# A change to a kernel

A Trainium2 kernel in raw Bass. Each change is traced through the code before it is run; then its result is given, and at the end why.

## The inputs

From the reference program:

~~~python
kernel_name = 'mk_vit_tower_d2_tok_img768_r4_ec25e6'
~~~

The reference program's inputs, by name, type and shape:

~~~text
x: float32 [16, 3, 96, 96]
L0_tok_ln1_g: float32 [768]
L0_tok_ln1_b: float32 [768]
L0_tok_W: float32 [768, 192]
L0_tok_b: float32 [192]
L0_tok_ln2_g: float32 [192]
L0_tok_ln2_b: float32 [192]
L0_tok_cls_token: float32 [192]
L0_tok_pos_embed: float32 [1, 37, 192]
L0_attn_log_slope: float32 [12]
L0_attn_Wq: float32 [192, 192]
L0_attn_Wk: float32 [192, 192]
L0_attn_Wv: float32 [192, 192]
L0_attn_Wo: float32 [192, 192]
L0_attn_Wg1: float32 [192, 16]
L0_attn_Wg2: float32 [16, 192]
L0_attn_ln_w: float32 [192]
L0_attn_ln_b: float32 [192]
L0_ffn_norm1_w: float32 [192]
L0_ffn_w_qkv: float32 [192, 1152]
L0_ffn_w_out: float32 [768, 192]
L0_ffn_norm2_w: float32 [192]
L0_ffn_w_router: float32 [192, 16]
L0_ffn_w_gate_up: float32 [16, 192, 768]
L0_ffn_w_down: float32 [16, 384, 192]
L1_attn_w_qkv: float32 [576, 192]
L1_attn_g_qkv: float32 [192]
L1_attn_w_proj: float32 [192, 192]
L1_attn_g_proj: float32 [192]
L1_ffn_gate_weight: float32 [8, 192]
L1_ffn_gate_bias: float32 [8]
L1_ffn_w1: float32 [8, 128, 192]
L1_ffn_w2: float32 [8, 192, 128]
L1_ffn_w3: float32 [8, 128, 192]
L1_ffn_sw1: float32 [128, 192]
L1_ffn_sw2: float32 [192, 128]
L1_ffn_sw3: float32 [128, 192]
~~~

## The kernel

This version passes the check below. Parts that the changes do not touch are left out, as marked.

~~~python
from contextlib import ExitStack
import numpy as np
import concourse.bass as bass
from concourse import mybir
ALU = mybir.AluOpType
ACT = mybir.ActivationFunctionType
AX = mybir.AxisListType
F32 = mybir.dt.float32
BF16 = mybir.dt.bfloat16
U32 = mybir.dt.uint32
IMAGES = 16
PATCHES = 36
# ... lines 13 to 15 left out
TILES = -(-IMAGES // PER_TILE)
GROUP = 3
GROUPS = TILES // GROUP
COLS = GROUP * ROWS
# ... lines 20 to 76 left out
def vit_tower(nc, consts, patches, patch_cols, w_patch, ln1_gb, rows_e, pos_rows, cls_rows, slopes, wqk1, wv1, wo1, wg1, wg2,
              norm_wide, wqk2, wv2, wout2, wrouter0, w_gate_up, w_down, w_tern, g_tern, w_gate1, gate_bias,
              w13, w2, out):
    with ExitStack() as ctx:
        S = Semaphores(nc, ctx)
# ... lines 82 to 234 left out
        dq_wide = [part(area, at, 128, "i h s", i=GROUP * PER_TILE, h=3, s=SEQ)
# ... lines 236 to 246 left out
        def by_tile(slot, width=E, rows=ROWS):
            return slot[:].rearrange("p b (s x) -> p (b s) x", s=2)[0:rows, 0:GROUP, 0:width]
        def tile_cols(t):
            return slice(t * ROWS, (t + 1) * ROWS)
        def group_tiles(g):
            return range(g * GROUP, (g + 1) * GROUP)
        def gt(g):
            return slice(g * GROUP, (g + 1) * GROUP)
        def gcols(g, n=COLS):
            return slice(g * COLS, g * COLS + n)
        def on_tiles(ap, n=GROUP):
# ... lines 258 to 262 left out
        def take(pe, key, *freed_by):
            n = ring["uses"] % RING
            for s, value in ring["freed"][n]:
                pe.wait_ge(S[s], value)
            ring["freed"][n] = list(freed_by)
            ring["uses"] += 1
            slot_of[key] = psum[n]
            return psum[n]
# ... lines 271 to 278 left out
        WHOLE = [min(GROUP, TOKENS // ROWS - g * GROUP) for g in range(GROUPS)]
# ... lines 280 to 288 left out
        def _(pe):
            mm, tr = nc.tensor.matmul, nc.tensor.transpose
            def busy(bank, products):
                for _ in range(products):
                    mm(bank, ident_bf[:], on_tiles(ident_bf[:], 4), start=True, stop=True)
            def rows_to_columns(src, g, key, ready, *freed_by):
                slot = take(pe, key, *freed_by)
# ... lines 296 to 302 left out
            def project_rows(lhs, w, g, key, ready, *freed_by):
                slot = take(pe, key, *freed_by)
# ... lines 305 to 309 left out
            def project_split(lhs, w, g, key, ready, *freed_by):
                slot = take(pe, key, *freed_by)
# ... lines 312 to 315 left out
                for i, side in ((0, half(0)), (2, half(1)), (1, half(0))):
                    last = mm(tiles[:, i, :], lhs[side, 1, tile_cols(g * GROUP + i)], w[side, 1, :], start=False, stop=True,
# ... lines 318 to 321 left out
            slot = take(pe, "embed_rows", ("bias_rows_ready", 1))
# ... lines 323 to 330 left out
            for g in range(GROUPS):
                pe.wait_ge(S[f"patch_cols{g}"], 16)
                slot = take(pe, ("embed", g), ("embed_biased", g + 1))
                for i in range(GROUP):
# ... lines 335 to 341 left out
            for g in range(GROUPS):
                pe.wait_ge(S["x_normed"], g + 1)
                rows_to_columns(xn, g, ("x0_t", g), "x_turned", ("x_t_ready", 2 * g + 2))
                slot = take(pe, ("g1", g), ("g1_copied", g + 1))
# ... lines 346 to 350 left out
                for m in range(3):
                    slot = take(pe, ("qk1", g, m), ("qk1_silu", 3 * g + m + 1))
# ... lines 353 to 360 left out
                gates = [take(pe, ("gate1", g, u), ("gate1_tanh", 2 * g + u + 1)) for u in range(2)]
# ... lines 362 to 367 left out
            def energies(t):
                for jp in range(2):
                    slot = take(pe, ("energy", t, jp), ("energy_decayed", 2 * t + jp + 1))
# ... lines 371 to 376 left out
            def decay_values(t):
                slot = take(pe, ("decay_out", t), ("o1_gated", t + 1))
# ... lines 379 to 387 left out
            def project_out1(g):
                pe.wait_ge(S["o1_gated"], 3 * g + 3)
                slot = take(pe, ("attn1", g), ("attn1_normed", g + 1))
# ... lines 391 to 395 left out
            for t in range(TILES):
                pe.wait_ge(S["qk1_silu"], 3 * (t // GROUP) + 3)
                if t == GROUP + 1:
# ... lines 399 to 404 left out
            def project_qk2(g, u):
                n = 4 * g + u
                slot = take(pe, ("qk2", g, u), ("qk2_raw", n + 1))
# ... lines 408 to 416 left out
            def swap_qk2(g, u):
                n = 4 * g + u
                pe.wait_ge(S["qk2_raw"], n + 1)
                slot = take(pe, ("swap", g, u), ("qk2_sin", n + 1))
# ... lines 421 to 437 left out
            def masked_scores2(t):
                slot = take(pe, ("score2", t), ("below_max2", t + 1))
# ... lines 440 to 459 left out
            def turn_probs2(t):
                rows = images_of(t) * SEQ
                slot = take(pe, ("probs_t2", t), ("probs_t2", t + 1))
                busy(slot[:, 1, :], 3)
# ... lines 464 to 467 left out
            def attend2(t):
                rows = images_of(t) * SEQ
                pe.wait_ge(S["probs_t2"], t + 1)
                slot = take(pe, ("attend2", t), ("o2_t_ready", t + 1))
# ... lines 472 to 482 left out
            def project_out2(t):
                pe.wait_ge(S["o2_t_ready"], t + 1)
                slot = take(pe, ("attn2", t), ("hh_ready", t + 1))
# ... lines 486 to 490 left out
            for t in range(TILES):
                pe.wait_ge(S["qk2_rotated"], 4 * (t // GROUP) + 4)
                masked_scores2(t)
                if t >= 3:
                    pe.wait_ge(S["v2_copied"], (t - 3) // GROUP + 1)
# ... lines 496 to 514 left out
            def turn_probs3(t):
                rows = images_of(t) * SEQ
                slot = take(pe, ("probs_t3", t), ("probs_t3", t + 1))
                busy(slot[:, 1, :], 3)
                pe.wait_ge(S["probs"], 2 * TILES + t + 1)
                for q in range(4):
                    last = tr(slot[0:rows, 0, q * ROWS:(q + 1) * ROWS], p3[:, t % PB, q, 0:rows], ident[0:ROWS, 0:ROWS])
                last.then_inc(S["probs_turned"], 1)
# ... lines 523 to 532 left out
            def take_up(n):
                return [take(pe, ("ff", n, side), ("ff_hidden" if side else "ff_silu", n + 1)) for side in range(2)]
# ... lines 535 to 540 left out
            def feed_down(n, down, pieces, hidden_after):
                for g in range(GROUPS):
                    slot = take(pe, ("down", n, g), ("ff_added", GROUPS * n + g + 1))
# ... lines 544 to 551 left out
            slot = take(pe, "ranks", ("ranks_used", 1))
# ... lines 553 to 559 left out
            slot = take(pe, "slot_ids", ("slots_ready", 1))
# ... lines 561 to 568 left out
            slot = take(pe, "tern_sum", ("tern_mean_ready", 1))
            mm(slot[:, 0, 0:2], ones[0:KH, :], tern_abs[:], start=True, stop=True).then_inc(S["tern_sum_done"], 1)
            def run_blocks(when):
                blocks = STAGES[when]
                def turn_block(n):
                    pe.wait_ge(S[f"block_in{n % XB}"], 16 * (n // XB + 1))
                    slot = take(pe, (when, "turned", n), ("block_columns", n + 1))
                    for c in range(2):
                        last = tr(slot[:, 0, c * BLOCK:(c + 1) * BLOCK], xb[:, n % XB, c * 128:(c + 1) * 128], ident)
                    last.then_inc(S["block_turned"], 1)
                def block_up(n):
                    pe.wait_ge(S["block_columns"], n + 1)
                    pe.wait_ge(S[f"block_up_loaded{n % HELD}"], 16 * (n // HELD + 1))
                    slot = take(pe, (when, "up", n), ("block_hidden", n + 1))
                    for m in range(FF0 // 128):
                        for side in range(2):
                            at = side * FF0 + m * 128
                            mm(slot[:, side, m * BLOCK:(m + 1) * BLOCK], up_wide[n % HELD][:, at:at + 128],
                               xb_t[:, n % 2, 0, :], start=(m == 0), stop=False, skip_group_check=True)
                    for m in range(FF0 // 128):
                        for side in range(2):
                            half = slice(KT * side, KT * side + KT)
                            last = mm(slot[:, side, m * BLOCK:(m + 1) * BLOCK],
                                      up_tall[n % HELD][half, m * 128:(m + 1) * 128], xb_t[half, n % 2, 1, :],
                                      start=False, stop=True, skip_group_check=True)
                            if m == FF0 // 128 - 1:
                                last.then_inc(S["block_up"], 1)
                def block_down(n):
                    pe.wait_ge(S["block_hidden"], n + 1)
                    pe.wait_ge(S[f"block_down_loaded{n % HELD}"], 16 * (n // HELD + 1))
                    slot = take(pe, (when, "down", n), ("block_out", n + 1))
                    for c in range(3):
                        last = mm(slot[:, 0, 0:E], hid_t[:, n % 2, c, :], down_w[n % HELD][:, c, :],
                                  start=(c == 0), stop=(c == 2))
                    last.then_inc(S["block_down"], 1)
                turn_block(blocks.start)
                for n in range(blocks.start, blocks.stop + 1):
                    if n + 1 < blocks.stop:
                        turn_block(n + 1)
                    if n < blocks.stop:
                        block_up(n)
                    if n > blocks.start:
                        block_down(n - 1)
                pe.wait_ge(S["block_out"], blocks.stop)
                ring["freed"] = [[] for _ in range(RING)]
            pe.wait_ge(S["slots_ready"], 1)
            late = late_needed(pe)
            run_blocks("first")
# ... lines 617 to 624 stand in the diff
                        last = tr(view[0:KH, c, i * 112:i * 112 + ROWS], q_int[:, t, c * KH:(c + 1) * KH],
                                  ident_bf[0:ROWS, 0:ROWS])
                last.then_inc(S["ints_turned"], 1)
            def project_ints(g):
                turn_ints(g, g)
                slot = take(pe, ("dq", g), ("dq_ready", g + 1))
                for i, t in enumerate(group_tiles(g)):
                    pe.wait_ge(S["diag_ready"], t + 1)
                    last = mm(slot[:, 0, i * ROWS:(i + 1) * ROWS], ones[0:ROWS, :], diag[:, t % 2, :],
                              start=True, stop=True)
                    last.then_inc(S["dq_done"], 1)
                pe.wait_ge(S["tern_ready"], 1)
                pe.wait_ge(S["ints_t_ready"], g + 1)
                cols = live_cols(g)
                for x in range(2):
                    slot = take(pe, ("qk3", g, x), ("qk3_scaled", 2 * g + x + 1))
                    for b in range(2):
                        for c in range(2):
                            at = b * TERN_K + x * 128
                            last = mm(slot[:, b, 0:cols], tern[:, c, at:at + 128], q_int_t[:, c, gcols(g, cols)],
                                      start=(c == 0), stop=(c == 1))
                    last.then_inc(S["qk3_done"], 1)
                project_rows(q_int_t, tern[:, :, TERN_V:TERN_OUT], g, ("v3", g), "v3_done", ("v3_scaled", g + 1))
            def scores3(t):
                slot = take(pe, ("score3", t), ("below_max", t + 1))
                for x in range(2):
                    for i in range(images_of(t)):
                        keys = slice(t * ROWS + i * SEQ, t * ROWS + (i + 1) * SEQ)
                        for b in range(2):
                            last = mm(slot[0:ROWS, b, x * ROWS + i * SEQ:x * ROWS + (i + 1) * SEQ],
                                      q3_wide[half(b), x, t * PER_TILE + i, :], k3[half(b), x, keys], start=True, stop=True)
                last.then_inc(S["score_done"], 1)
            def attend3(t):
                rows = images_of(t) * SEQ
                pe.wait_ge(S["probs_t3"], t + 1)
                slot = take(pe, ("attend3", t), ("o3_columns", t + 1))
                for i in range(images_of(t)):
                    for m in range(3):
                        for j in range(4):
                            head = 4 * m + j
                            triple, q_at = head // 3, head % 3 * SEQ
                            at = (t * PER_TILE + i) * V3 + head * (HD1 + 1)
                            last = mm(slot[32 * j:32 * j + 32, 0, m * ROWS + i * SEQ:m * ROWS + (i + 1) * SEQ],
                                      v3_flat[0:rows, at:at + 32],
                                      pt3[0:rows, t % PB, triple % 2 * 2 + triple // 2, q_at:q_at + SEQ],
                                      start=True, stop=True)
                last.then_inc(S["attended"], 1)
            def turn_back3(t):
                rows = images_of(t) * SEQ
                pe.wait_ge(S["o3_columns"], t + 1)
                slot = take(pe, ("o3_rows", t), ("o3_scaled", t + 1))
# ... lines 676 to 705 stand in the diff
            project_out3(1)
            pe.wait_ge(S["w_ff1_loaded"], 64)
            order = [EXPERTS1] + list(range(EXPERTS1))
            shared = []
            for g in range(GROUPS):
                pe.wait_ge(S["x_normed"], 6 + g + 1)
                rows_to_columns(xn, g, ("x4_t", g), "x_turned", ("x_t_ready", 8 + 2 * g + 2))
                if not shared:
                    shared = take_up(0)
                pe.wait_ge(S["x_t_ready"], 8 + 2 * g + 1)
                up_wide_pass(shared, order[0], g)
                pe.wait_ge(S["x_t_ready"], 8 + 2 * g + 2)
                up_tall_pass(shared, order[0], g)
            for g in range(GROUPS):
                project_split(x_t, wr1_sb, g, ("logits1", g), "logits1_done", ("logits1_sigmoid", g + 1))
            for n in range(1, EXPERTS1 + 2):
                if n <= EXPERTS1:
                    feed_up(n, order[n])
                feed_down(n - 1, w2_sb[:, order[n - 1]].unsqueeze(1), 1, n)
        @block.sync
        def _(sp):
            def load(dst, src, sem):
                sp.dma_start(dst, src).then_inc(S[sem], 16)
            first = CONST_AT["is_patch"][0] + 1
            load(wp_sb[:], w_patch.rearrange("(c p) e -> p c e", p=128), "w_patch_loaded")
            load(ln1_sb[:], ln1_gb, "ln1_loaded")
            load(patch_t[:, 0], patch_cols[0], "patch_cols0")
            for t in group_tiles(0):
                load(patch_all[:, t, :], patches[t], "patch_loaded0")
            load(re_all[:], rows_e, "rows_loaded")
            load(patch_t[:, 1], patch_cols[1], "patch_cols1")
            load(c_sb[:, 0:first], consts[:, 0:first], "ident_loaded")
            load(pos_all, pos_rows, "pos_loaded")
            load(cls_all, cls_rows, "pos_loaded")
            for t in group_tiles(1):
                load(patch_all[:, t, :], patches[t], "patch_loaded1")
            load(c_sb[:, first:], consts[:, first:], "consts_loaded")
            load(slope_all[:], slopes, "slopes_loaded")
            load(wqk1_all[:], wqk1, "w_attn1_loaded")
            load(wv1_sb[:], wv1, "w_attn1_loaded")
            load(wo1_sb[:], wo1, "w_attn1_loaded")
            load(wg1_sb[:], wg1, "w_attn1_loaded")
# ... lines 748 to 785 left out
            for g in range(GROUPS):
                sp.wait_ge(S["x_normed"], 4 + g + 1)
                rows = xs_dram[g * GROUP * PITCH:(g + 1) * GROUP * PITCH, :]
# ... lines 789 to 799 left out
            for g in range(GROUPS):
                for k in range(2):
                    at = k * PADDED + g * GROUP * PITCH
                    load(yg_all[:, k, gt(g), :],
                         ys_dram[at:at + GROUP * PITCH, :].rearrange("(t p) n -> p t n", p=PITCH), f"tokens_back{g}")
            load(w13_all[:], w13, "w_ff1_loaded")
            load(w2_sb[:], w2.rearrange("e p n -> p e n"), "w_ff1_loaded")
            for g in range(GROUPS):
                sp.wait_ge(S["ff_added"], GROUPS * (EXPERTS1 + 1) - (GROUPS - 1 - g))
                for p, q in ((0, 96), (96, ROWS)):
                    sp.dma_start(whole_tiles(g)[p:q], h[3][p:q, g * GROUP:g * GROUP + WHOLE[g], :]).then_inc(S["stored"], 16)
# ... lines 811 to 841 left out
            nc.gpsimd.tensor_copy(before_bf[:], const("before"))
# ... lines 843 to 903 left out
        def _(act):
# ... lines 905 to 966 left out
            def turned_probs3(t):
                act.wait_ge(S["probs_turned"], 2 * TILES + t + 1)
                if t >= PB:
                    act.wait_ge(S["attended"], TILES + t - PB + 1)
                rows = images_of(t) * SEQ
                fn(pt3[0:rows, t % PB].rearrange("p q n -> p (q n)"), slot_of[("probs_t3", t)][0:rows, 0, 0:4 * ROWS],
                   ACT.Copy).then_inc(S["probs_t3"], 1)
# ... lines 974 to 985 left out
                act.wait_ge(S["norm_rstd"], nth(RMS_MOE, g))
                for t in group_tiles(g):
                    last = fn(xr[:, t, E:WIDE], hh[:, t, 128:E], ACT.Copy, scale=rstd[:, RMS_MOE, t:t + 1])
                last.then_inc(S["rows_doubled"], 1)
                columns(("m_t", g), 4 + g + 1, g, m_t, "m_t_ready", norm=1)
            act.wait_ge(S["top0_ready"], 1)
            fn(pair_w[:, 1, :], rt[0][:, :, 0], ACT.Exp).then_inc(S["router_exp"], 1)
            def run_blocks(when):
                blocks = STAGES[when]
                def block_columns(n):
                    act.wait_ge(S["block_turned"], n + 1)
                    if n >= 2:
                        act.wait_ge(S["block_up"], 2 * (n - 1))
                    for c in range(2):
                        last = fn(xb_t[:, n % 2, c, :], slot_of[(when, "turned", n)][:, 0, c * BLOCK:(c + 1) * BLOCK],
                                  ACT.Copy, scale=nwide_sb[:, 1, c:c + 1])
                    last.then_inc(S["block_columns"], 1)
                block_columns(blocks.start)
                for n in blocks:
                    if n + 1 < blocks.stop:
                        block_columns(n + 1)
                    act.wait_ge(S["block_up"], 2 * n + 1)
                    if n >= 2:
                        act.wait_ge(S["block_hidden"], n - 1)
                    fn(sb_silu[:, n % 2, :], slot_of[(when, "up", n)][:, 0, 0:3 * BLOCK],
                       ACT.Silu).then_inc(S["block_silu"], 1)
            act.wait_ge(S["slots_ready"], 1)
            late = late_needed(act)
            run_blocks("first")
            with act.If(late):
                run_blocks("late")
            def silu(n):
                act.wait_ge(S["ff_up"], 2 * n + 1)
                if n >= 2:
                    act.wait_ge(S["ff_hidden"], n - 1)
                for g in range(GROUPS):
                    last = fn(silu_buf[:, n % 2, gcols(g, live_cols(g))], slot_of[("ff", n, 0)][:, g, 0:live_cols(g)],
                              ACT.Silu)
                last.then_inc(S["ff_silu"], 1)
            def int_columns(n, g):
                act.wait_ge(S["ints_turned"], n + 1)
                view = slot_of[("ints_t", n)][:].bitcast(BF16)
                for c in range(2):
# ... lines 1029 to 1035 stand in the diff
                src = slot_of[("dq", g)][:, 0, 0:cols]
                fn(dq[:, gcols(g, cols)], src, ACT.Copy)
                for n in range(3):
# ... lines 1039 to 1044 stand in the diff
                for i, t in enumerate(group_tiles(g)):
                    for n in range(images_of(t)):
                        last = fn(v3[:, t * PER_TILE + n, :, 0:HD1], src[:, i, :].rearrange("p (k d) -> p k d", k=HEADS),
                                  ACT.Copy, scale=v3_scale[:, t, n:n + 1])
                last.then_inc(S["v3_scaled"], 1)
            def columns3(t):
                act.wait_ge(S["attended"], TILES + t + 1)
                if t >= 2:
                    act.wait_ge(S["o3_turned"], t - 1)
                rows = images_of(t) * SEQ
# ... lines 1055 to 1074 stand in the diff
                columns(("x4_t", g), 6 + g + 1, g, x_t, "x_t_ready")
            silu(0)
            for g in range(GROUPS):
                act.wait_ge(S["logits1_done"], g + 1)
                fn(lg[:, gt(g), 0:EXPERTS1], by_tile(slot_of[("logits1", g)], EXPERTS1),
                   ACT.Sigmoid).then_inc(S["logits1_sigmoid"], 1)
            for n in range(1, EXPERTS1 + 1):
                silu(n)
            act.wait_ge(S["ff_added"], GROUPS * (EXPERTS1 + 1))
            rest = out[WHOLE_ROWS:TOKENS, :]
            for p, q in ((0, 32), (32, TOKENS - WHOLE_ROWS)):
                act.dma_start(rest[p:q], h[3][p:q, TILES - 1, :]).then_inc(S["stored"], 16)
        @block.vector
        def _(dve):
            v = nc.vector
            link = {"n": 0}
            def after(ins):
                link["n"] += 1
                ins.then_inc(S["dve_step"], 1)
                dve.wait_ge(S["dve_step"], link["n"])
            def statistics(norm, g, src, square=False, pieces=1, rms=None, plain=True, begun=0):
                width = src.shape[2] // pieces
                for i, t in enumerate(group_tiles(g)):
                    if i < begun:
                        continue
                    for p in range(pieces):
                        last = v.bn_stats(stats[:, t, p, :], src[:, i, p * width:(p + 1) * width])
                after(last)
                for t in group_tiles(g):
                    last = v.bn_aggr(mv[:, norm, t, :], stats[:, t, 0:pieces, :].rearrange("p a b -> p (a b)"))
                after(last)
                if square:
                    after(v.tensor_tensor(vt[:, norm, gt(g)], mv[:, norm, gt(g), 0], mv[:, norm, gt(g), 0], ALU.mult))
                    v.scalar_tensor_tensor(ve[:, norm, gt(g)], vt[:, norm, gt(g)], EPS[norm], mv[:, norm, gt(g), 1],
                                           ALU.add, ALU.add).then_inc(S["norm_var"], 1)
                if rms is not None:
                    v.tensor_scalar(ve[:, rms, gt(g)], mv[:, norm, gt(g), 1], 1.0 + EPS[rms], EPS[norm] * EPS[rms],
                                    ALU.mult, ALU.add).then_inc(S["norm_var"], 1)
                if not square and plain:
                    v.tensor_scalar(ve[:, norm, gt(g)], mv[:, norm, gt(g), 1], EPS[norm], None,
                                    ALU.add).then_inc(S["norm_var"], 1)
            def normalise(norm, g, dst, src, centre=True, rms=None):
# ... lines 1117 to 1130 left out
            dve.wait_ge(S["patch_loaded0"], 16 * GROUP)
# ... lines 1132 to 1138 left out
            for g in range(GROUPS):
                if g:
                    dve.wait_ge(S["patch_loaded1"], 16 * GROUP)
# ... lines 1142 to 1169 left out
            def gated(t):
                dve.wait_ge(S["decay_out_done"], t + 1)
                dve.wait_ge(S["gate1_tanh"], 2 * (t // GROUP) + 2)
# ... lines 1173 to 1200 left out
            for t in range(TILES):
                if t == GROUP + 1:
                    decay_norm_statistics(0)
                decayed(t)
                if t == GROUP + 1:
# ... lines 1206 to 1208 left out
                if t == GROUP + 1:
# ... lines 1210 to 1303 left out
            for t in range(TILES - 4, GROUP):
                out_rows2(t)
            for g in range(GROUPS):
# ... lines 1307 to 1309 left out
                dve.wait_ge(S["hh_ready"], GROUP * (g + 1))
# ... lines 1311 to 1424 left out
            def hidden(n, buffer, piece):
                dve.wait_ge(S["ff_silu"], n + 1)
                dve.wait_ge(S["ff_up"], 2 * n + 2)
                for g in range(GROUPS):
                    cols = gcols(g, live_cols(g))
                    last = v.tensor_tensor(hid[:, buffer, piece, cols], silu_buf[:, n % 2, cols],
                                           slot_of[("ff", n, 1)][:, g, 0:live_cols(g)], ALU.mult)
                last.then_inc(S["ff_hidden"], 1)
            def add_expert(n, dst, weight):
                for g in range(GROUPS):
                    dve.wait_ge(S["ff_down"], GROUPS * n + g + 1)
                    for i, t in enumerate(group_tiles(g)):
                        rows = min(ROWS, TOKENS - t * ROWS)
                        last = v.scalar_tensor_tensor(dst[0:rows, t, :], by_tile(slot_of[("down", n, g)], rows=rows)[:, i, :],
                                                      weight(t, rows), dst[0:rows, t, :], ALU.mult, ALU.add)
                    last.then_inc(S["ff_added"], 1)
            def gained(g, norm, src, gain, centre):
                for i, t in enumerate(group_tiles(g)):
                    if centre:
                        last = v.scalar_tensor_tensor(qa[:, t, :], src[:, i, :], mv[:, norm, t, 0:1], gt_sb[:, gain, :],
                                                      ALU.subtract, ALU.mult)
                    else:
                        last = v.tensor_tensor(qa[:, t, :], src[:, i, :], gt_sb[:, gain, :], ALU.mult)
                after(last)
                return v.tensor_reduce(amax[:, gt(g), 0:1], qa[:, gt(g), :], AX.X, ALU.max, apply_absolute_value=True)
            def quantise(g, n, scale):
                k = n // 2
                after(v.tensor_tensor(amax[:, gt(g), 0], amax[:, gt(g), 0], scale, ALU.mult))
                after(v.tensor_scalar(amax[:, gt(g), 1:2], amax[:, gt(g), 0:1], 1e-5, 1.0 / 127.0, ALU.max, ALU.mult))
                after(v.reciprocal(amax[:, gt(g), 2:3], amax[:, gt(g), 1:2]))
                v.tensor_scalar(amax[:, gt(g), 3:4], amax[:, gt(g), 1:2], tern_mean[0:ROWS, k:k + 1], None, ALU.mult)
                after(v.tensor_tensor(amax[:, gt(g), 2], amax[:, gt(g), 2], scale, ALU.mult))
                for t in group_tiles(g):
                    last = v.tensor_scalar(qb[:, t, :], qa[:, t, :], amax[:, t, 2:3], 127.0, ALU.mult, ALU.min)
                after(last)
                after(v.tensor_scalar(qb[:, gt(g), :], qb[:, gt(g), :], -128.0, MAGIC, ALU.max, ALU.add))
                v.tensor_scalar(q_int[:, gt(g), :], qb[:, gt(g), :], MAGIC, None, ALU.subtract).then_inc(S["quantised"], 1)
            def h2_rows(g):
                dve.wait_ge(S[f"tokens_back{g}"], 32)
                for k in range(2):
                    for t in group_tiles(g):
                        rows = min(ROWS, TOKENS - t * ROWS)
# ... lines 1467 to 1472 stand in the diff
                dve.wait_ge(S["norm_rstd"], nth(RMS_TERN, g))
                quantise(g, g, rstd[:, RMS_TERN, gt(g)])
                after(v.tensor_tensor(v3_scale[:, gt(g), :], along(amax[:, gt(g), 3], PER_TILE),
                                      on_tiles(const("image", ROWS)), ALU.mult))
                v.tensor_copy(v3[:, 9 * g:9 * g + live_cols(g) // SEQ, :, HD1].rearrange("p (t i) h -> p t i h", i=PER_TILE)
                              if g == 0 else v3[:, 9:9 + 6, :, HD1].rearrange("p (t i) h -> p t i h", i=PER_TILE),
                              const("image", ROWS).unsqueeze(1).unsqueeze(3).to_broadcast([ROWS, 3 - g, PER_TILE, HEADS]))
                if g == 1:
                    v.tensor_copy(v3[:, 15, :, HD1], const("image", ROWS)[:, 0:1].to_broadcast([ROWS, HEADS]))
                v.memset(v3_flat[:, IMAGES * V3:], 0.0).then_inc(S["v3_edges"], 1)
                for t in group_tiles(g):
                    if t >= 2:
                        dve.wait_ge(S["dq_done"], t - 1)
                    v.tensor_scalar(diag[:, t % 2, :], ident[0:ROWS, 0:ROWS], amax[:, t, 3:4], None,
                                    ALU.mult).then_inc(S["diag_ready"], 1)
            def queries_and_keys3(g):
                dve.wait_ge(S["dq_ready"], g + 1)
                cols = live_cols(g)
                images = cols // SEQ
                for x in range(2):
                    dve.wait_ge(S["qk3_done"], 2 * g + x + 1)
                    slot = slot_of[("qk3", g, x)]
                    v.tensor_tensor(k3[:, x, gcols(g, cols)], slot[:, 1, 0:cols], dq[:, gcols(g, cols)], ALU.mult)
                    v.tensor_tensor(
                        q3_wide[:, x, 9 * g:9 * g + images].rearrange("p i (h s) -> p i h s", s=SEQ),
                        slot[:, 0, 0:cols].rearrange("p (i s) -> p i s", s=SEQ).unsqueeze(2).to_broadcast(
                            [128, images, 3, SEQ]),
                        dq_wide[g][:, 0:images], ALU.mult).then_inc(S["qk3_scaled"], 1)
            def below_max3(t):
                dve.wait_ge(S["score_done"], 2 * TILES + t + 1)
                if t >= PB:
                    dve.wait_ge(S["probs_turned"], 2 * TILES + t - PB + 1)
                slot = slot_of[("score3", t)][0:ROWS, :, 0:2 * ROWS]
                dst = p3[:, t % PB].rearrange("p q n -> p (q n)")
                if images_of(t) == PER_TILE:
                    groups = 2 * PER_TILE
                    src = slot.rearrange("p b (g k) -> p b g k", k=SEQ)
                    dst = dst.rearrange("p (b g k) -> p b g k", b=2, k=SEQ)
                else:
                    groups = 2
                    src = slot.rearrange("p b (x n) -> p b x n", x=2)[:, :, :, 0:SEQ]
                    dst = dst.rearrange("p (b x n) -> p b x n", b=2, x=2)[:, :, :, 0:SEQ]
                top_neg = nmax[:, t, 0:2 * groups].rearrange("p (b g) -> p b g", b=2)
                after(v.tensor_reduce(top_neg, src, AX.X, ALU.max, negate=True))
                v.tensor_tensor(dst, src, top_neg.unsqueeze(3).to_broadcast([ROWS, 2, groups, SEQ]),
                                ALU.add).then_inc(S["below_max"], 1)
            def scaled3(t):
                dve.wait_ge(S["o3_turned"], t + 1)
                rows = images_of(t) * SEQ
                src = slot_of[("o3_rows", t)][0:rows, 0, 0:384].rearrange("p (i d) -> p i d", d=32)
                after(v.reciprocal(rsum[0:rows, t, :], src[:, :, HD1]))
# ... lines 1524 to 1542 stand in the diff
            def h3_rows(g):
                dve.wait_ge(S["attn3_done"], g + 1)
                src = by_tile(slot_of[("attn3", g)])
                for i, t in enumerate(group_tiles(g)):
                    last = v.scalar_tensor_tensor(h[3][:, t, :], src[:, i, :], amax[:, t, 3:4], h[2][:, t, :],
                                                  ALU.mult, ALU.add)
# ... lines 1549 to 1564 stand in the diff
            hidden(0, 0, 0)
            dve.wait_ge(S["w_ff1_loaded"], 64)
            dve.wait_ge(S["logits1_sigmoid"], 2)
            score = lg[:, :, 0:EXPERTS1]
            after(v.tensor_tensor(rt[0][:, :, 0:8], score, on_tiles(gb_sb[:], TILES), ALU.add))
            pairs = rt[0][:, :, 0:8].rearrange("p t (g e) -> p t g e", e=2)
            after(v.memset(rt[1][:], MASKED))
            after(v.tensor_tensor(rt[1][:, :, 0:4], pairs[:, :, :, 0], pairs[:, :, :, 1], ALU.add))
            def two_largest(values, width, hot):
                for t in range(TILES):
                    last = v.max(top[:, t, :], values[:, t, 0:8])
                after(last)
                for t in range(TILES):
                    last = v.max_index(top_i[:, t, :], top[:, t, :], values[:, t, 0:8])
                after(last)
                after(v.tensor_copy(top_f[:], top_i[:, :, 0:2]))
                numbers = on_tiles(const("iota", ROWS)[:, 0:width], TILES)
                v.tensor_tensor(hot, numbers, along(top_f[:, :, 0], width), ALU.is_equal)
                after(v.tensor_tensor(rt[3][:, :, 0:width], numbers, along(top_f[:, :, 1], width), ALU.is_equal))
                after(v.tensor_tensor(hot, hot, rt[3][:, :, 0:width], ALU.add))
            two_largest(rt[1][:], 4, rt[2][:, :, 0:4])
            in_group = rt[4][:, :, 0:8].rearrange("p t (g e) -> p t g e", e=2)
            v.tensor_copy(in_group[:, :, :, 0], rt[2][:, :, 0:4])
            after(v.tensor_copy(in_group[:, :, :, 1], rt[2][:, :, 0:4]))
            v.tensor_tensor(rt[1][:, :, 0:8], rt[0][:, :, 0:8], rt[4][:, :, 0:8], ALU.mult)
            after(v.tensor_scalar(rt[5][:, :, 0:8], rt[4][:, :, 0:8], -MASKED, MASKED, ALU.mult, ALU.add))
            after(v.tensor_tensor(rt[1][:, :, 0:8], rt[1][:, :, 0:8], rt[5][:, :, 0:8], ALU.add))
            two_largest(rt[1][:], 8, rt[2][:, :, 0:8])
            after(v.tensor_tensor(rt[4][:, :, 0:8], rt[2][:, :, 0:8], score, ALU.mult))
            after(v.tensor_reduce(rden[:, :, 0:1], rt[4][:, :, 0:8], AX.X, ALU.add))
            after(v.tensor_scalar(rden[:, :, 0:1], rden[:, :, 0:1], 1e-6, None, ALU.add))
            after(v.reciprocal(rden[:, :, 1:2], rden[:, :, 0:1]))
            after(v.tensor_tensor(comb1, rt[4][:, :, 0:8], along(rden[:, :, 1], 8), ALU.mult))
            for n in range(1, EXPERTS1 + 2):
                if n <= EXPERTS1:
                    hidden(n, n % 2, 0)
                if n == 1:
                    add_expert(0, h[3], lambda t, rows: 1.0)
                else:
                    dve.wait_ge(S["ff_added"], GROUPS * (n - 1))
                    add_expert(n - 1, h[3], lambda t, rows: comb1[0:rows, t, n - 2:n - 1])
def constants():
# ... lines 1607 to 1718 left out
~~~

## The check

Each version is built for the chip and then run in the instruction-level simulator with its race detector on. The run must end, and the outputs must be finite and agree with the reference within bounds. A version can fail by a data race, a semaphore race, a deadlock, NaN or inf, wrong values, a read of memory that it has not written, or a refusal by the build. The simulator fills memory that was never written with NaN and refuses most reads of bytes that still belong to an earlier tile. The race detector takes semaphore waits and drains, with what follows from them, as order. Queue order serves between TensorE's matmuls and transposes, except in the row-tile case below; on another engine it does not order a compute instruction's write after an earlier compute instruction's read, whatever the distance. It also counts as data races, when nothing orders them, two engines on one PSUM bank and 32-partition quadrant, reads included; two matmuls from different row tiles of one tiling mode into one bank and quadrant; and two Pool instructions in which different Q7 cores both read or both write the same 16 partitions, the cores being counted from each operand's start partition. A wait on an engine's compute instruction covers its earlier compute instructions. Most reads of SBUF or PSUM bytes last written under another tensor's name are refused, padding included.

## Change 1, to the kernel above

~~~diff
--- before.py
+++ after.py
@@ -617,8 +617,9 @@
             with pe.If(late):
                 run_blocks("late")
             def turn_ints(g, n):
+                slot = take(pe, ("ints_t", n), ("ints_t_ready", n + 1))
+                busy(slot[:, 1, :], (64, 0, 10, 10)[n])
                 pe.wait_ge(S["quantised"], n + 1)
-                slot = take(pe, ("ints_t", n), ("ints_t_ready", n + 1))
                 view = slot[:].bitcast(BF16)
                 for c in range(2):
                     for i, t in enumerate(group_tiles(g)):
@@ -676,30 +677,41 @@
                 for m in range(3):
                     last = tr(slot[0:rows, 0, m * 128:(m + 1) * 128], o3_c[:, t % 2, m * ROWS:m * ROWS + rows], ident)
                 last.then_inc(S["o3_turned"], 1)
-            project_ints(0)
-            for t in range(TILES):
-                if t == 1:
-                    project_ints(1)
-                pe.wait_ge(S["qk3_scaled"], 2 * (t // GROUP) + 2)
-                scores3(t)
-                if t >= 1:
-                    turn_probs3(t - 1)
-                if t >= 2:
-                    pe.wait_ge(S["v3_edges"], 2)
-                    pe.wait_ge(S["v3_scaled"], (t - 2) // GROUP + 1)
-                    attend3(t - 2)
-                if t >= 3:
-                    turn_back3(t - 3)
             def project_out3(g):
                 pe.wait_ge(S["ints_t_ready"], 2 + g + 1)
                 project_rows(q_int_t, tern[:, :, TERN_OUT:], g, ("attn3", g), "attn3_done", ("h3_ready", g + 1))
-            turn_probs3(TILES - 1)
-            turn_back3(TILES - 3)
-            pe.wait_ge(S["v3_scaled"], GROUPS)
-            attend3(TILES - 2)
-            attend3(TILES - 1)
-            turn_back3(TILES - 2)
-            turn_back3(TILES - 1)
+            project_ints(0)
+            pe.wait_ge(S["qk3_scaled"], 2)
+            scores3(0)
+            scores3(1)
+            turn_probs3(0)
+            scores3(2)
+            turn_probs3(1)
+            pe.wait_ge(S["v3_edges"], 1)
+            pe.wait_ge(S["v3_scaled"], 1)
+            attend3(0)
+            project_ints(1)
+            turn_probs3(2)
+            attend3(1)
+            turn_back3(0)
+            pe.wait_ge(S["qk3_scaled"], 4)
+            scores3(3)
+            attend3(2)
+            turn_back3(1)
+            scores3(4)
+            turn_probs3(3)
+            turn_back3(2)
+            scores3(5)
+            turn_probs3(4)
+            pe.wait_ge(S["v3_edges"], 2)
+            pe.wait_ge(S["v3_scaled"], 2)
+            attend3(3)
+            turn_probs3(5)
+            turn_back3(3)
+            attend3(4)
+            turn_back3(4)
+            attend3(5)
+            turn_back3(5)
             turn_ints(0, 2)
             project_out3(0)
             turn_ints(1, 3)
@@ -1029,7 +1041,7 @@
                     last = fn(q_int_t[:, c, gcols(g)].rearrange("p (i x) -> p i x", x=ROWS),
                               view[0:KH, c, 0:3 * 112].rearrange("p (i x) -> p i x", x=112)[:, :, 0:ROWS], ACT.Copy)
                 last.then_inc(S["ints_t_ready"], 1)
-            def scales_and_values(g):
+            def scales3(g):
                 int_columns(g, g)
                 act.wait_ge(S["dq_done"], 3 * g + 3)
                 cols = live_cols(g)
@@ -1039,6 +1051,7 @@
                     last = fn(dq_wide[g][:, 0:cols // SEQ, n, :], src.rearrange("p (i s) -> p i s", s=SEQ), ACT.Copy,
                               scale=const("triple")[:, n:n + 1])
                 last.then_inc(S["dq_ready"], 1)
+            def values3(g):
                 act.wait_ge(S["v3_done"], g + 1)
                 act.wait_ge(S["v3_edges"], g + 1)
                 src = by_tile(slot_of[("v3", g)])
@@ -1055,20 +1068,32 @@
                 fn(o3_c[:, t % 2, :].rearrange("p (m n) -> p m n", m=3)[:, :, 0:rows],
                    slot_of[("attend3", t)][:, 0, 0:COLS].rearrange("p (m n) -> p m n", m=3)[:, :, 0:rows],
                    ACT.Copy).then_inc(S["o3_columns"], 1)
-            scales_and_values(0)
-            for t in range(TILES):
+            def exps3(t):
                 act.wait_ge(S["below_max"], t + 1)
                 p = p3[:, t % PB, :, 0:images_of(t) * SEQ]
                 fn(p, p, ACT.Exp).then_inc(S["probs"], 1)
-                if t == 0:
-                    scales_and_values(1)
-                if t >= 1:
-                    turned_probs3(t - 1)
-                if t >= 2:
-                    columns3(t - 2)
-            turned_probs3(TILES - 1)
-            columns3(TILES - 2)
-            columns3(TILES - 1)
+            scales3(0)
+            values3(0)
+            exps3(0)
+            exps3(1)
+            turned_probs3(0)
+            exps3(2)
+            turned_probs3(1)
+            columns3(0)
+            scales3(1)
+            turned_probs3(2)
+            columns3(1)
+            values3(1)
+            exps3(3)
+            columns3(2)
+            exps3(4)
+            turned_probs3(3)
+            exps3(5)
+            turned_probs3(4)
+            columns3(3)
+            turned_probs3(5)
+            columns3(4)
+            columns3(5)
             for g in range(GROUPS):
                 int_columns(2 + g, g)
             for g in range(GROUPS):
@@ -1467,6 +1492,7 @@
                         last = v.scalar_tensor_tensor(h[2][0:rows, t, :], yg[0:rows, k, t, :], pair_w[0:rows, k, t:t + 1],
                                                       h[2][0:rows, t, :], ALU.mult, ALU.add)
                     after(last)
+            def h2_statistics(g):
                 statistics(LN_H2, g, h[2][:, gt(g), :], rms=RMS_TERN, plain=False)
                 after(gained(g, LN_H2, h[2][:, gt(g), :], 0, centre=True))
             def quantised_rows(g):
@@ -1524,19 +1550,25 @@
                 v.tensor_tensor(o3[0:rows, t, :].rearrange("p (i d) -> p i d", d=HD1), src[:, :, 0:HD1],
                                 along(rsum[0:rows, t, :], HD1), ALU.mult).then_inc(S["o3_scaled"], 1)
             h2_rows(0)
+            h2_statistics(0)
             quantised_rows(0)
             v.memset(o3[:, TILES - 1, :], 0.0)
             h2_rows(1)
             queries_and_keys3(0)
+            below_max3(0)
+            h2_statistics(1)
+            below_max3(1)
             quantised_rows(1)
-            below_max3(0)
+            below_max3(2)
             queries_and_keys3(1)
-            for t in range(1, TILES):
-                below_max3(t)
-                if t >= 3:
-                    scaled3(t - 3)
+            below_max3(3)
+            scaled3(0)
+            scaled3(1)
+            below_max3(4)
+            scaled3(2)
             dve.wait_ge(S["o3_scaled"], 3)
             statistics(RMS_PROJ, 0, o3[:, gt(0), :], square=True)
+            below_max3(5)
             def quantised_projection(g):
                 dve.wait_ge(S["norm_rstd"], nth(RMS_PROJ, g))
                 quantise(g, 2 + g, rstd[:, RMS_PROJ, gt(g)])
@@ -1549,16 +1581,15 @@
                 last.then_inc(S["h3_ready"], 1)
                 dve.wait_ge(S["h3_ready"], g + 1)
                 statistics(LN_H3, g, h[3][:, gt(g), :])
-            scaled3(TILES - 3)
             after(gained(0, RMS_PROJ, o3[:, gt(0), :], 1, centre=False))
-            scaled3(TILES - 2)
-            scaled3(TILES - 1)
             quantised_projection(0)
+            for t in range(GROUP, TILES):
+                scaled3(t)
             dve.wait_ge(S["o3_scaled"], TILES)
             statistics(RMS_PROJ, 1, o3[:, gt(1), :], square=True)
             after(gained(1, RMS_PROJ, o3[:, gt(1), :], 1, centre=False))
+            h3_rows(0)
             quantised_projection(1)
-            h3_rows(0)
             normalise(LN_H3, 0, xn[:, gt(0), :], h[3][:, gt(0), :]).then_inc(S["x_normed"], 1)
             h3_rows(1)
             normalise(LN_H3, 1, xn[:, gt(1), :], h[3][:, gt(1), :]).then_inc(S["x_normed"], 1)
~~~

### Trace

**Step 1. The diff, hunk by hunk.**
- `turn_ints`: the `take` moves above the `quantised` wait. A `busy` of 64, 0, 10 or 10 matmuls is added on bank 1 of the slot.
- PE main order: the loop over `t` becomes an explicit list. `project_ints(1)` now follows `attend3(0)`, and the `v3_edges`/`v3_scaled` waits become 1 and 1, then 2 and 2. This touches the PSUM ring order, `score_done`, `probs_turned` and `attended`.
- ACT: `scales_and_values` splits into `scales3` and `values3`. The exps become `exps3`, and the order is listed by hand.
- DVE: `h2_statistics` splits out of `h2_rows`. `below_max3` and `scaled3` are reordered around `quantised_rows(1)`, `queries_and_keys3(1)` and the projection.
- DVE tail: `h3_rows(0)` moves ahead of `quantised_projection(1)`.

**Step 2. Is the added `busy` safe on its slot?**
It calls `mm(bank, ident_bf[:], on_tiles(ident_bf[:], 4), start=True, stop=True)`, which gives 4 × 128 = 512 fp32 columns, one whole 2 KiB bank. It comes after the `take`, so the previous reader has been waited for. The transposes into `view[0:KH, c, ...]` follow on the same PE queue and overwrite what is read. With `n = 1` the loop runs zero times. Operands: SBUF inputs, PSUM output, legal. This closes on `slot = take(...)` standing first.

**Step 3. How many slots has the ring?**
The value of `RING` is left out. A slot has two banks: `slot[:, 0, ...]` and `slot[:, 1, :]`, the latter filled with 512 fp32 columns by `busy`. The Trainium skill's PSUM page gives 8 banks of 2 KiB per partition, so `RING` is at most 4.

**Step 4. The takes in the new PE order.**
`run_blocks` resets the freed lists. Numbered from there, each with its freeing condition:
1. `ints_t 0`: `ints_t_ready` 1
2. `dq 0`: `dq_ready` 1
3. `qk3 0,0`: `qk3_scaled` 1
4. `qk3 0,1`: `qk3_scaled` 2
5. `v3 0`: `v3_scaled` 1
6. `score3 0`: `below_max` 1
7. `score3 1`: `below_max` 2
8. `probs_t3 0`: `probs_t3` 1
9. `score3 2`: `below_max` 3
10. `probs_t3 1`: `probs_t3` 2
11. `attend3 0`: `o3_columns` 1
12. `ints_t 1`: `ints_t_ready` 2
13. `dq 1`: `dq_ready` 2

With four slots, take 13 reuses the slot of take 9. It therefore waits for `below_max >= 3`, through `for s, value in ring["freed"][n]: pe.wait_ge(S[s], value)`.

**Step 5. First trips, group 0.**
DVE runs `quantised_rows(0)`. `diag` for t = 0 and 1 needs no wait, and t = 2 waits `dq_done >= 1`, which PE's first `dq 0` matmul supplies. PE ends `dq 0` with `dq_done` = 3, since `last.then_inc(S["dq_done"], 1)` is inside the loop over three tiles.

ACT `scales3(0)` gives `ints_t_ready` 1 and `dq_ready` 1. DVE `queries_and_keys3(0)` gives `qk3_scaled` 2. PE issues scores 0 and 1, DVE runs `below_max3(0)`, `h2_statistics(1)` and `below_max3(1)`, and `below_max` stands at 2.

ACT does `values3(0)`, `exps3(0)`, `exps3(1)`. PE turns probs 0, and ACT `turned_probs3(0)` gives `probs_t3` 1. Nothing blocks up to here.

**Step 6. Does the middle stretch advance?**
PE: `scores3(2)` takes slot 9 after `v3_scaled` 1. `turn_probs3(1)` takes after `below_max` 1 and has its exps from `exps3(1)`. `attend3(0)` needs `probs_t3` 1 and `below_max` 2, both met. `turn_ints(1, 1)` takes after `probs_t3` 1 and waits `quantised >= 2`.

DVE: after `below_max3(1)` the next call is `quantised_rows(1)`, and only then `below_max3(2)`. In `quantised_rows(1)`, `quantise` raises `quantised` to 2 and `v3_edges` goes to 2. Then comes the loop `for t in group_tiles(g)` with `dve.wait_ge(S["dq_done"], t - 1)`:
- t = 3 needs 2, met.
- t = 4 needs 3, met.
- t = 5 needs 4, not yet met.

**Step 7. Can `dq_done` reach 4?**
Only the first `dq 1` matmul supplies it, after `slot = take(pe, ("dq", g), ...)`. By step 4 that take waits `below_max >= 3`. The third `below_max` increment is in `below_max3(2)`, queued on DVE behind the t = 5 wait. PE waits for DVE and DVE waits for PE: a closed cycle with no timing in it.

**Step 8. Does a smaller ring escape?**
With three slots, take 13 reuses take 10 and waits `probs_t3 >= 2`. ACT gives that in `turned_probs3(1)`, which follows `exps3(2)`, and that waits `below_max >= 3`: the same cycle. With two, take 12 already waits on take 10, and the same cycle holds it. More than four slots do not fit.

**Step 9. Does the old order have this cycle?**
There `project_ints(1)` came straight after `scores3(0)` and `score3 1` followed it. Its `dq 1` was take 8, reusing take 4 and waiting `qk3_scaled` 2, which DVE had given before `quantised_rows(1)`. No `below_max` stood in that path, so the cycle comes from the reordering.

**Step 10. The remaining places, briefly.**
`attend3(0)` with `v3_edges` 1 reads images 0 to 2 and runs a few columns into image 3, all of group 0. DVE's edge writes for g = 1 start at image 9, so they are disjoint.

`attend3(2)` runs past image 8 into image 9, which ACT writes in `values3(1)`. With four slots the take for `score3 3`, ahead of it, reuses the `v3 1` slot and waits `v3_scaled` 2, so that read would be ordered.

The order of `norm_var` increments (tern 0, tern 1, projection 0, projection 1, then h3) is unchanged, so the `nth` counts hold. The code that produces `norm_rstd` is left out. No fault found here precedes the cycle.

**Step 11. Weighing.**
The cycle of step 7 is met on every schedule: PE is held at the take for `dq 1`, DVE at the `diag` wait for t = 5, and ACT behind them at `exps3(2)`. No earlier race was found in the printed lines. The forecast is that the run will stop without ending, as a deadlock.

Verdict before the run: it deadlocks (chance of passing: 3 in 100).

### Result

The version deadlocked.

~~~text
DeadlockException: Deadlock detected!
simulate(): machine quiescent with 23 timeline(s) still parked — deadlock:
  core 0 I-1694: parked on SemWait { wait: SyncWait { sync_type: semaphore, id: 200, ant_name: Some("below_max"), wait_mode: sem_ge_imm, wait_value: Some(3), wait_reg: None }, receive_overhead_ns: 12 }
  core 0 I-2565: parked on SemWait { wait: SyncWait { sync_type: semaphore, id: 215, ant_name: Some("ff_added"), wait_mode: sem_ge_imm, wait_value: Some(17), wait_reg: None }, receive_overhead_ns: 0 }
  core 0 I-2871: parked on SemWait { wait: SyncWait { sync_type: semaphore, id: 233, ant_name: Some("norm_var"), wait_mode: sem_ge_imm, wait_value: Some(17), wait_reg: None }, receive_overhead_ns: 35 }
  core 0 I-3259: parked on SemWait { wait: SyncWait { sync_type: semaphore, id: 200, ant_name: Some("below_max"), wait_mode: sem_ge_imm, wait_value: Some(3), wait_reg: None }, receive_overhead_ns: 8 }
[cut]
~~~

## Trying a fix

Step 7 found it: two of the printed `below_max` waits, parked at 3, match the PE take for `dq 1` and ACT's `exps3(2)`; `norm_var` 17 and `ff_added` 17 lie downstream. The print is cut. `below_max3(2)` must precede `quantised_rows(1)`, freeing both while keeping the new PE order.

~~~diff
--- before.py
+++ after.py
@@ -1559,6 +1559,6 @@
             h2_statistics(1)
             below_max3(1)
+            below_max3(2)
             quantised_rows(1)
-            below_max3(2)
             queries_and_keys3(1)
             below_max3(3)
~~~

`scores3(2)` needs `v3_scaled` 1, not `quantised` 2, so `below_max3(2)` can run first. The `dq 1` take then passes and supplies `dq_done` 4. Recounting later takes with four slots finds no cycle through `o3_rows 5`, and the `norm_var` order is unchanged. The main risk is a race or aliased buffer in left-out lines that the deadlock hid, notably `dq_wide` and the value of `PB`. Passing remains likely. Chance of passing: 85 in 100.

The patched version passed the check.

The run confirms that the cycle is gone and that no second fault shows in the simulator; the patched version was not run on a chip. The swap cures the fault and keeps the new PE and ACT orders. It gives up starting `quantised_rows(1)` before the scores of t = 2. The `diag` loop could instead be split off behind `below_max3(2)` (not run). Tying a parked wait to `dq 1` assumes four slots, though `RING` is left out. DVE's wait for `dq_done` 4 is not among the printed lines; it is read from the code, and the patch, which changes only what DVE does before that wait, bears it out.

## Why change 1 failed

The rule that decides the case is the code's: a queue stops at an unmet wait, so a wait that its own queue must later release can never be met. In the passing kernel `project_ints(1)` followed `scores3(0)`, so with four slots its `dq` take needed only a `qk3` slot that was already free. A chip would hang too (not run); the Trainium skill's page "Debugging Trainium Hangs" lists unsatisfiable semaphore waits as a cause.

The trace in hindsight. The forecast was right. Steps 6 and 7 decided it, and they hold.

Step 8 is incomplete. With three slots take 12 already reuses take 9, and with two slots take 11 does, so PE would stop earlier, still on `below_max` 3. The cycle holds in each case. The message fits all three counts, so it does not settle `RING`, which is left out; step 3 inferred its bound.

Step 10's doubts raised no second fault; the patched version's pass covers them in the simulator only.

To carry over. When a hand-written issue order moves takes from a PSUM ring, renumber them, find whose release each take awaits, and check that the releasing call is not queued on its engine behind a wait that only work after this very take can feed, directly or through other engines.
